# A change to a kernel

A Trainium2 kernel in raw Bass. Each change is traced through the code before it is run; then its result is given, and at the end why.

## The inputs

From the reference program:

~~~python
kernel_name = 'mk_recurrent_d1_jaxref_r4_314db7'
~~~

The reference program's inputs, by name, type and shape:

~~~text
L0_attn_hidden_states: float32 [16, 1024, 256]
L0_attn_Wq: float32 [256, 256]
L0_attn_Wk: float32 [256, 256]
L0_attn_Wv: float32 [256, 256]
L0_attn_Wb: float32 [256, 4]
L0_attn_wq_conv: float32 [256, 4]
L0_attn_wk_conv: float32 [256, 4]
L0_attn_wv_conv: float32 [256, 4]
L0_attn_fir_long: float32 [4, 64, 64]
L0_attn_fir_short: float32 [4, 64, 5]
L0_attn_Wg1: float32 [272, 256]
L0_attn_bg1: float32 [256]
L0_attn_Wg2: float32 [256, 4]
L0_attn_bg2: float32 [4]
L0_attn_logit_temp: float32 [1]
L0_attn_conv_res_logit: float32 [4]
L0_attn_Wres: float32 [256, 4]
L0_attn_bres: float32 [4]
L0_attn_Wog1: float32 [264, 128]
L0_attn_bog1: float32 [128]
L0_attn_Wog2: float32 [128, 1]
L0_attn_bog2: float32 [1]
L0_attn_norm_w: float32 [64]
L0_attn_Wo: float32 [256, 256]
L0_ffn_W: float32 [256, 256]
L0_ffn_b: float32 [256]
L0_ffn_V_r: float32 [256, 32]
L0_ffn_C: float32 [256, 32]
~~~

## The kernel

This version passes the check below. Parts that the changes do not touch are left out, as marked.

~~~python
import concourse.bass as bass
from concourse import mybir
from contextlib import ExitStack
F32 = mybir.dt.float32
ALU = mybir.AluOpType
ACT = mybir.ActivationFunctionType
AX = mybir.AxisListType
P = 128
D = 256
H = 4
DH = D // H
CD = D // P
ST = 512
SUB = ST // P
# ... lines 15 to 26 left out
def build(nc, x, w, out):
    tokens = x.shape[0]
    seq = 1024
    NB = tokens // seq
    TPB = seq // P
    NT = NB * TPB
    NST = NB * 2
    def dram(name, shape):
        return nc.dram_tensor(name, shape, F32, kind="Internal").ap()
    xnT_d = dram("xnT_d", (NST, P, CD, ST))
    qkT_d = dram("qkT_d", (NST, P, 4, ST))
    k_d = dram("k_d", (NST, P, SUB, D))
    v_d = dram("v_d", (NST, P, SUB, D))
# ... lines 40 to 45 left out
    with top:
        ident = top.enter_context(nc.sbuf_tensor("ident", [P, P], F32))
        token_tab = top.enter_context(nc.sbuf_tensor("token_tab", [P, NT, 3 * H], F32))
        phase_project(nc, x, w, NB, ident, token_tab, xnT_d, qkT_d, k_d, v_d, diag_d, scale_d, pad_d)
        with nc.sbuf_tensor("time_buf", [P, NT, D], F32) as time_buf:
            phase_mix_time(nc, NB, NT, TPB, time_buf, v_d, s_d, diag_d, scale_d, inv_d, pad_d)
            if out is not None:
                phase_recur(nc, x, w, out, NB, TPB, NT, ident, token_tab, time_buf,
                            xnT_d, qkT_d, k_d, v_d, s_d, inv_d)
def phase_project(nc, x, w, NB, ident, token_tab, xnT_d, qkT_d, k_d, v_d, diag_d, scale_d, pad_d):
    NST = NB * 2
    x_v = x.rearrange("(n s p) d -> n p s d", s=SUB, p=P)
    ctx = ExitStack()
    with ctx:
        def sb(name, shape):
            return ctx.enter_context(nc.sbuf_tensor(name, shape, F32))
        def sem(name):
            return ctx.enter_context(nc.semaphore(name))
# ... lines 64 to 66 left out
        w_small = sb("w_small", [P, CD, 2 * H])
# ... lines 68 to 75 left out
        pad = sb("pad", [P, CD, 2, PAD])
        xin = pair("xin", [P, SUB, D])
        xn = pair("xn", [P, SUB, D])
        xnT = pair("xnT", [P, CD, ST])
        pre = pair("pre", [P, NM, KC - 1 + ST])
        acc = pair("acc", [P, NM, ST])
        qkvT = pair("qkvT", [P, NM, ST])
        sq = sb("sq", [P, 4, ST])
        k_tok = pair("k_tok", [P, SUB, D])
        v_tok = pair("v_tok", [P, SUB, D])
        gram = pair("gram", [P, SUB, H, P])
        bn = sb("bn", [P, SUB, 6])
        mv = pair("mv", [P, SUB, 2])
        var_eps = pair("var_eps", [P, SUB])
        rstd = pair("rstd", [P, SUB])
        small = sb("small", [P, SUB, 4 * H])
        tanh_half = sb("tanh_half", [P, SUB, 2 * H])
        sig = sb("sig", [P, SUB, 2 * H])
        inv_k2 = sb("inv_k2", [P, SUB, H])
        scale_tok = sb("scale_tok", [P, SUB, H])
        scale_T = pair("scale_T", [SUB * H, P])
        bank = [ctx.enter_context(nc.psum_tensor(f"bank{i}", [P, 512], F32)) for i in range(8)]
        x_bank, kv_bank, proj_bank, gram_bank, small_bank = bank[0], bank[1:3], bank[3:5], bank[5:7], bank[7]
        small_ps = small_bank[:, 0:SUB * 4 * H].rearrange("p (s c) -> p s c", s=SUB)
        scale_ps = small_bank[0:SUB * H, 256:256 + P]
        weights_in = sem("weights_in")
        late_in = sem("late_in")
        ident_ready = sem("ident_ready")
        consts_ready = sem("consts_ready")
        zeros_ready = sem("zeros_ready")
        pad_out = sem("pad_out")
        static_step = sem("static_step")
        x_in = [sem(f"x_in{i}") for i in range(2)]
        ln_step = sem("ln_step")
        rstd_ready = sem("rstd_ready")
        xn_ready = sem("xn_ready")
        x_turned = sem("x_turned")
        x_evac = sem("x_evac")
        projected = sem("projected")
        proj_free = sem("proj_free")
        halo_ready = sem("halo_ready")
        tap_step = sem("tap_step")
        act_ready = sem("act_ready")
        qkvT_free = sem("qkvT_free")
        sq_ready = sem("sq_ready")
        kv_turned = sem("kv_turned")
        kv_free = sem("kv_free")
# ... lines 123 to 128 stand in the diff
        tanh_done = sem("tanh_done")
        scale_turned = sem("scale_turned")
        scale_evac = sem("scale_evac")
        stored_xnT, stored_qkT, stored_kv, stored_diag = (
            [sem(f"stored_{what}{i}") for i in range(2)] for what in ("xnT", "qkT", "kv", "diag"))
        waits_passed = sem("waits_passed1")
        LN_STEPS, SMALL_STEPS, TAP_STEPS = 2 * SUB + 1, 4, (KC - 1) * NM
        DIAG_DMAS = NBLK + 1
        block = ctx.enter_context(nc.Block())
        def over(eng, body):
            body(0, False)
            with eng.Fori(0, NB - 3) as i:
                body(i + 1, False)
            body(NB - 2, False)
# ... lines 143 to 148 stand in the diff
            for u in range(2):
                for stored in (stored_xnT, stored_qkT, stored_kv, stored_diag):
                    sp.sem_inc(stored[u], 16)
            for m, (name, half) in enumerate((("Wk", 0), ("Wq", 0), ("Wk", 1), ("Wq", 1), ("Wv", 0), ("Wv", 1))):
                sp.dma_start(w_qkv[:, :, m * P:(m + 1) * P],
                             w[name].rearrange("(c p) n -> p c n", p=P)[:, :, half * P:(half + 1) * P])\
                    .then_inc(weights_in, 16)
            for m, (name, half) in enumerate((("wk", 0), ("wq", 0), ("wk", 1), ("wq", 1), ("wv", 0), ("wv", 1))):
                sp.dma_start(taps[:, m, :], w[name][half * P:(half + 1) * P, :]).then_inc(weights_in, 16)
            sp.dma_start(w_small[:, :, 0:H], w["Wb"].rearrange("(c p) n -> p c n", p=P)).then_inc(weights_in, 16)
            sp.dma_start(w_small[:, :, H:2 * H], w["Wres"].rearrange("(c p) n -> p c n", p=P)).then_inc(weights_in, 16)
            sp.wait_ge(zeros_ready, 3)
            sp.dma_start(small_bias[:, 3 * H:4 * H], w["bres"].partition_broadcast(P)).then_inc(late_in, 16)
            sp.dma_start(static_tmp[:, :], w["res_logit"].partition_broadcast(P)).then_inc(late_in, 16)
            for c in range(CD):
                sp.dma_start(pad[:, c, 0, P - 1:P - 1 + FL], w["fir_long"][c * P:(c + 1) * P, :]).then_inc(late_in, 16)
                sp.dma_start(pad[:, c, 1, P - 1:P - 1 + FS], w["fir_short"][c * P:(c + 1) * P, :]).then_inc(late_in, 16)
            sp.wait_ge(late_in, 16 * (2 + 2 * CD))
            for c in range(CD):
                for kind in range(2):
                    sp.dma_start(pad_d[c * P:(c + 1) * P, kind],
                                 pad[:, c, kind:kind + 1, :].broadcast_to([P, BLK, PAD])).then_inc(pad_out, 16)
            def body(b, last):
                for u in range(2):
                    n = b * 2 + u
                    sp.wait_ge(x_evac, n * 2 + 2)
                    sp.dma_start(xnT_d[bass.ds(n, 1)].rearrange("a p c t -> p (a c) t"), xnT[u][:, :, :])\
                        .then_inc(stored_xnT[u], 16)
                    sp.wait_ge(act_ready, n * 3 + 2)
                    sp.dma_start(qkT_d[bass.ds(n, 1)].rearrange("a p c t -> p (a c) t"), qkvT[u][:, 0:4, :])\
                        .then_inc(stored_qkT[u], 16)
                    sp.wait_ge(gram_free, n * H + H + 2)
                    for c in range(NBLK):
                        rows = (u * NBLK + c) * SUB * H
                        sp.dma_start(
                            diag_d[bass.ds(b, 1), rows:rows + SUB * H].rearrange("a r i j -> i (a r) j"),
                            gram[u][c * BLK:(c + 1) * BLK, :, :, c * BLK:(c + 1) * BLK]
                            .rearrange("i s h j -> i (s h) j")).then_inc(stored_diag[u], 16)
                    sp.wait_ge(kv_free, n * 4 + 4 + 2)
                    sp.dma_start(v_d[bass.ds(n, 1)].rearrange("a p s d -> p (a s) d"), v_tok[u][:, :, :])\
# ... lines 189 to 193 left out
            def store_scale(n, b, u):
                sp.wait_ge(scale_evac, n + 2)
                sp.sem_inc(waits_passed, 1)
                half = scale_d[bass.ds(b, 1), u * P // 2:(u + 1) * P // 2]
                sp.dma_start(half.rearrange("a (c r) i -> r (a c) i", c=NBLK),
                             scale_T[u][:, :].rearrange("r (c i) -> r c i", c=NBLK)).then_inc(stored_diag[u], 16)
            over(sp, body)
            store_scale(NST - 1, NB - 1, 1)
            for u in range(2):
                sp.wait_ge(stored_xnT[u], 16 * NB + 16)
                sp.wait_ge(stored_qkT[u], 16 * NB + 16)
                sp.wait_ge(stored_kv[u], 32 * NB + 16)
                sp.wait_ge(stored_diag[u], 16 * DIAG_DMAS * NB + 16)
            sp.wait_ge(pad_out, 16 * 2 * CD)
        @block.gpsimd
        def _(pool):
            for u in range(2):
                pool.dma_start(xin[u][:, :, :], x_v[u]).then_inc(x_in[u], 16)
            pool.memset(ident[:, :], 0.0).then_inc(ident_ready, 1)
            pool.wait_ge(ident_ready, 1)
            pool.affine_select(out=ident[:, :], in_=ident[:, :], compare_op=ALU.not_equal, fill=1.0,
                               base=0, pattern=[[-1, P]], channel_multiplier=1).then_inc(ident_ready, 1)
            pool.memset(small_exp[:, :, 0:H], 0.5)
            pool.memset(small_exp[:, :, H:2 * H], -0.5)
            pool.memset(inv_e[:, :], 1.0 / E_CONST)
            pool.memset(ln_exp[:, :], -0.5).then_inc(consts_ready, 1)
            pool.wait_ge(consts_ready, 1)
            pool.wait_ge(late_in, 16 * (2 + 2 * CD))
            pool.tensor_tensor(static_gate[:, :], inv_e[:, :], static_tmp[:, :], ALU.pow)\
                .then_inc(static_step, 1)
            def rstd_of(n, u):
                pool.wait_ge(ln_step, n * LN_STEPS + LN_STEPS)
                pool.tensor_tensor(rstd[u][:, :], var_eps[u][:, :], ln_exp[:, :], ALU.pow).then_inc(rstd_ready, 1)
            def load_x(n, u):
                pool.wait_ge(xn_ready, n - 1)
                pool.dma_start(xin[u][:, :, :], x_v[bass.ds(n, 1)].rearrange("a p s d -> p (a s) d"))\
                    .then_inc(x_in[u], 16)
            def norms(n):
                pool.wait_ge(small_sb, n + 2)
                pool.tensor_tensor(token_tab[:, bass.ds(n * SUB, SUB), 0:2 * H], small[:, :, 0:2 * H],
                                   small_exp[:, :, :], ALU.pow).then_inc(pow_ready, 1)
# ... lines 235 to 244 stand in the diff
                    pool.wait_ge(act_ready, n * 3 + 2)
                    pool.tensor_tensor(sq[:, :, :], qkvT[u][:, 0:4, :], qkvT[u][:, 0:4, :], ALU.mult)\
                        .then_inc(sq_ready, 1)
# ... lines 248 to 253 stand in the diff
        def _(dve):
            dve.sem_inc(small_sb, 1)
            dve.memset(pad[:, :, :, :], 0.0).then_inc(zeros_ready, 2)
            dve.memset(small_bias[:, 0:2 * H], L2_EPS)
            dve.memset(small_bias[:, 2 * H:3 * H], 0.0).then_inc(zeros_ready, 1)
            dve.memset(pre[0][:, :, 0:KC - 1], 0.0)
            dve.memset(head_ones[:, :], 0.0).then_inc(zeros_ready, 1)
            dve.wait_ge(zeros_ready, 4)
            dve.memset(head_ones[0:DH, 0:1], 1.0)
            dve.memset(head_ones[DH:P, 1:2], 1.0).then_inc(zeros_ready, 1)
            dve.wait_ge(static_step, 1)
            dve.tensor_scalar(static_tmp[:, :], static_gate[:, :], 1.0, None, ALU.add).then_inc(static_step, 1)
            dve.wait_ge(static_step, 2)
            dve.reciprocal(static_gate[:, :], static_tmp[:, :]).then_inc(static_step, 1)
            dve.wait_ge(static_step, 3)
            dve.wait_ge(weights_in, 16 * n_early)
            def statistics(n, b, u):
                dve.wait_ge(x_in[u], b * 16 + 16)
                if not isinstance(n, int) or n > 1:
                    dve.wait_ge(rstd_ready, n - 1)
                for s in range(SUB):
                    dve.bn_stats(bn[:, s, :], xin[u][:, s, :]).then_inc(ln_step, 1)
                dve.wait_ge(ln_step, n * LN_STEPS + SUB)
                dve.sem_inc(waits_passed, 1)
                for s in range(SUB):
                    dve.bn_aggr(mv[u][:, s, :], bn[:, s, :]).then_inc(ln_step, 1)
                dve.wait_ge(ln_step, n * LN_STEPS + 2 * SUB)
                dve.tensor_scalar(var_eps[u][:, :], mv[u][:, :, 1], LN_EPS, None, ALU.add).then_inc(ln_step, 1)
            def normalize(n, u):
                dve.wait_ge(rstd_ready, n + 1)
                if not isinstance(n, int) or n > 1:
                    dve.wait_ge(x_turned, n * 2 - 2)
                for s in range(SUB):
                    ins = dve.tensor_scalar(xn[u][:, s, :], xin[u][:, s, :], mv[u][:, s, 0:1], rstd[u][:, s:s + 1],
                                            ALU.subtract, ALU.mult)
                ins.then_inc(xn_ready, 1)
            def convolve(n, b, u, between):
                if u == 1:
                    dve.wait_ge(proj_free, n * NM + NM + 2)
                    dve.tensor_copy(pre[1][:, :, 0:KC - 1], pre[0][:, :, ST:ST + KC - 1]).then_inc(halo_ready, 1)
                    dve.wait_ge(halo_ready, b + 1)
                for j in range(KC - 1):
                    if j == KC - 2 and between:
                        between()
                    for m in range(NM):
                        if j:
                            dve.wait_ge(tap_step, n * TAP_STEPS + (j - 1) * NM + m + 1)
                        else:
                            dve.wait_ge(proj_free, n * NM + m + 1 + 2)
                        dve.scalar_tensor_tensor(acc[u][:, m, :], pre[u][:, m, j:j + ST], taps[:, m, j:j + 1],
                                                 acc[u][:, m, :], ALU.mult, ALU.add).then_inc(tap_step, 1)
            def take_small(n):
                dve.wait_ge(small_ready, n + 2)
                dve.tensor_tensor(small[:, :, :], small_ps,
                                  small_bias[:, :].unsqueeze(1).broadcast_to([P, SUB, 4 * H]),
                                  ALU.add).then_inc(small_sb, 1)
            def scalars(n):
                base = n * SMALL_STEPS
                dve.wait_ge(small_sb, n + 2)
                dve.reciprocal(inv_k2[:, :, :], small[:, :, 0:H]).then_inc(small_step, 1)
                dve.wait_ge(tanh_done, n + 1)
                dve.tensor_scalar(sig[:, :, :], tanh_half[:, :, :], 0.5, 0.5, ALU.mult, ALU.add).then_inc(small_step, 1)
                dve.wait_ge(small_step, base + 2)
                dve.tensor_tensor(token_tab[:, bass.ds(n * SUB, SUB), 2 * H:3 * H], sig[:, :, H:2 * H],
                                  static_gate[:, :].unsqueeze(1).broadcast_to([P, SUB, H]), ALU.mult)\
                    .then_inc(small_step, 1)
                dve.tensor_tensor(scale_tok[:, :, :], sig[:, :, 0:H], inv_k2[:, :, :], ALU.mult)\
                    .then_inc(small_step, 1)
                dve.wait_ge(pow_ready, n + 1)
# ... lines 323 to 338 stand in the diff
        @block.scalar
        def _(act):
            act.sem_inc(kv_free, 2)
            act.sem_inc(proj_free, 2)
            act.sem_inc(gram_free, 2)
            act.sem_inc(qkvT_free, 2)
            act.sem_inc(scale_evac, 1)
            act.wait_ge(weights_in, 16 * n_early)
            def tanh_of(n):
                act.wait_ge(small_sb, n + 2)
                act.activation(tanh_half[:, :, :], small[:, :, 2 * H:4 * H], ACT.Tanh, scale=0.5)\
                    .then_inc(tanh_done, 1)
            def take_scales(n, u):
                act.wait_ge(scale_turned, n + 1)
# ... lines 353 to 359 stand in the diff
                    act.activation(xnT[u][:, c, :], x_bank[:, :], ACT.Copy).then_inc(x_evac, 1)
            def evacuate_proj(n, b, u, between):
                if not isinstance(n, int) or n > 1:
                    act.wait_ge(tap_step, (n - 1) * TAP_STEPS)
                    if u == 0:
                        act.wait_ge(halo_ready, b)
                for m in range(NM):
                    if m >= NM // 2:
                        between(m - NM // 2)
                    act.wait_ge(projected, n * NM + m + 1)
                    act.activation(pre[u][:, m, KC - 1:KC - 1 + ST], proj_bank[m % 2][:, :], ACT.Copy)
                    act.activation(acc[u][:, m, :], proj_bank[m % 2][:, :], ACT.Identity,
                                   scale=taps[:, m, KC - 1:KC]).then_inc(proj_free, 1)
            def body(b, last):
                for u in range(2):
                    n = b * 2 + u
                    def silu(j):
                        if j == 0:
                            if not first(n):
                                tanh_of(n - 1)
                            act.wait_ge(qkvT_free, n + 1)
                            act.wait_ge(stored_qkT[u], b * 16 + 16)
                        act.wait_ge(tap_step, n * TAP_STEPS + 2 * NM + 2 * j + 2)
                        act.activation(qkvT[u][:, 2 * j:2 * j + 2, :], acc[u][:, 2 * j:2 * j + 2, :], ACT.Silu)\
                            .then_inc(act_ready, 1)
                    if last and u == 1:
# ... lines 386 to 392 stand in the diff
                        act.wait_ge(gram_ready, n * H + h + 1)
                        act.activation(gram[u][:, :, h, :], gram_bank[h % 2][:, :].rearrange("p (s i) -> p s i", s=SUB),
                                       ACT.Copy).then_inc(gram_free, 1)
                    act.wait_ge(stored_kv[u], b * 32 + 16)
                    for j, (dst, s) in enumerate(((v_tok, 0), (v_tok, 2), (k_tok, 0), (k_tok, 2))):
                        act.wait_ge(kv_turned, n * 4 + j + 1)
                        act.activation(dst[u][:, s:s + 2, :], kv_bank[j % 2][:, :].rearrange("p (s d) -> p s d", s=2),
# ... lines 400 to 407 stand in the diff
        @block.tensor
        def _(pe):
            pe.sem_inc(small_ready, 1)
            pe.wait_ge(ident_ready, 2)
            pe.wait_ge(zeros_ready, 5)
            pe.wait_ge(weights_in, 16 * n_early)
            def turn_scales(n):
# ... lines 415 to 428 stand in the diff
                    pe.wait_ge(proj_free, n * NM + m + 1)
                    for c in range(CD):
                        ins = pe.matmul(proj_bank[m % 2][:, :], w_qkv[:, c, m * P:(m + 1) * P], xnT[u][:, c, :],
                                        start=(c == 0), stop=(c == CD - 1))
                    ins.then_inc(projected, 1)
# ... lines 434 to 441 stand in the diff
                        rows = slice((h % 2) * DH, (h % 2) * DH + DH)
                        pe.wait_ge(gram_free, n * H + h + 1)
                        for s in range(SUB):
                            kT = qkvT[u][rows, 2 * (h // 2), s * P:(s + 1) * P]
                            ins = pe.matmul(gram_bank[h % 2][:, s * P:(s + 1) * P], kT, kT, start=True, stop=True)
                        ins.then_inc(gram_ready, 1)
                    for j, (m0, step, s0) in enumerate(((4, 1, 0), (4, 1, 2), (0, 2, 0), (0, 2, 2))):
                        pe.wait_ge(kv_free, n * 4 + j + 1)
                        for s in range(2):
                            for c in range(CD):
                                ins = pe.transpose(kv_bank[j % 2][:, s * D + c * P:s * D + (c + 1) * P],
                                                   qkvT[u][:, m0 + step * c, (s0 + s) * P:(s0 + s + 1) * P], ident[:, :])
                        ins.then_inc(kv_turned, 1)
# ... lines 455 to 475 stand in the diff
    GC = 4
    GROUPS = D // GC
    SC = 32
    GPS = SC // GC
    PB = 2
    ctx = ExitStack()
    with ctx:
        def sb(name, shape):
            return ctx.enter_context(nc.sbuf_tensor(name, shape, F32))
        def sem(name):
            return ctx.enter_context(nc.semaphore(name))
        toep = [sb(f"toep{i}", [P, GC, 2, WT]) for i in range(2)]
        short = [sb(f"short{i}", [P, NT, SC]) for i in range(2)]
        lower = [sb(f"lower{i}", [P, PB, BLK, BLK]) for i in range(2)]
        scale = [sb(f"scale{i}", [P, PB, BLK]) for i in range(2)]
        inv = sb("inv", [P, PB, BLK, BLK])
        prod = sb("prod", [P, PB, BLK * BLK // 4])
        bank = [ctx.enter_context(nc.psum_tensor(f"mix_bank{i}", [P, 512], F32)) for i in range(4)]
        long_bank, short_bank = bank[0:2], bank[2:4]
        v_in = sem("v_in")
        toep_in = [sem(f"toep_in{i}") for i in range(2)]
        conv_ready = sem("conv_ready")
        conv_free = sem("conv_free")
        short_out = [sem(f"short_out{i}") for i in range(2)]
        lower_in = [sem(f"lower_in{i}") for i in range(2)]
        inv_step = sem("inv_step")
        inv_out = [sem(f"inv_out{i}") for i in range(2)]
        INV_STEPS = 3 + 2 * (BLK - 1) + 1
        block = ctx.enter_context(nc.Block())
        @block.sync
        def _(sp):
            pad_rows = pad_d.rearrange("d k r t -> (d k) (r t)")
            NCH = max(1, v_d.shape[0] // 8)
            for i in range(0, v_d.shape[0], NCH):
                sp.dma_start(time_buf[:, i * SUB:(i + NCH) * SUB, :].rearrange("p (n s) d -> p n (s d)", s=SUB),
                             v_d[i:i + NCH].rearrange("n p s d -> p n (s d)")).then_inc(v_in, 16)
            with sp.Fori(0, GROUPS // 2) as i:
                for u in range(2):
                    g = i * 2 + u
# ... lines 515 to 576 left out
        def _(act):
            act.sem_inc(conv_free, 4)
            for half in range(2):
                act.sem_inc(short_out[half], 16)
# ... lines 581 to 601 left out
        def _(pe):
            pe.sem_inc(conv_ready, 2)
# ... lines 604 to 620 left out
def phase_recur(nc, x, w, out, NB, TPB, NT, ident, token_tab, time_buf, xnT_d, qkT_d, k_d, v_d, s_d, inv_d):
    NP = NT // 2
    NST = NT // SUB
    SHORT_T, LONG_T, V_T, DELTA_T, OUT_T = range(5)
# ... lines 625 to 628 left out
    with ctx:
        def sb(name, shape):
            return ctx.enter_context(nc.sbuf_tensor(name, shape, F32))
        def pair(name, shape):
            return [sb(f"{name}{i}", shape) for i in range(2)]
        def sem(name):
            return ctx.enter_context(nc.semaphore(name))
# ... lines 636 to 652 left out
        keep = sb("keep", [P, NST])
# ... lines 654 to 662 left out
        xnT = pair("xnT3_", [P, CD, 2 * P])
# ... lines 664 to 697 left out
        bank = [ctx.enter_context(nc.psum_tensor(f"rec_bank{i}", [P, 512], F32)) for i in range(8)]
# ... lines 699 to 775 left out
        def after(A, steps=1):
            r, n, u = A
            if isinstance(r, int):
# ... lines 779 to 788 left out
        def since(eng, semaphore, value):
            if not isinstance(value, int) or value > 0:
# ... lines 791 to 800 left out
        def _(sp):
# ... lines 802 to 849 left out
            def load_xnT(n, u):
                sp.dma_start(xnT[u][:, :, :], xnT_d[bass.ds(n, 1), :, :, 2 * P * u:2 * P * u + 2 * P]
                             .rearrange("a p c t -> p (a c) t")).then_inc(xnT_in[u], 16)
            def passed():
                sp.sem_inc(loads_begun, 1)
# ... lines 855 to 965 left out
        def _(dve):
# ... lines 967 to 975 left out
            dve.memset(keep[:, 1:NST:2], 0.0).then_inc(setup_step, 1)
# ... lines 977 to 1032 left out
            def input_sums(A, t):
                r, n, u = A
                if t == SHORT_T:
                    dve.wait_ge(s_in[u], 16 * n + 16)
                if t == V_T:
                    dve.wait_ge(v_in[u], 16 * n + 16)
                head_sums(tensor_of(r, u, t), t, in_step, sq_in, 3 * r + t + 1, (u + t + 1) % 2, ssq[:, t, :])
# ... lines 1040 to 1068 left out
            def gate_features(r, u):
# ... lines 1070 to 1079 left out
                dve.tensor_tensor(og_feat[u][:, :, 1, :], feat_raw[:, :, V_T, :],
# ... lines 1081 to 1128 left out
            def mix(B):
# ... lines 1130 to 1132 left out
                for i, t in enumerate((LONG_T, DELTA_T, V_T)):
                    for a in range(2):
                        if i:
                            dve.wait_ge(mix_step, r * MIX_STEPS + 2 * i - 1 + a)
                        src = v_mix if t == V_T else tensor_of(r, u, t)
# ... lines 1138 to 1166 left out
            def fuse(r, u):
                dve.wait_ge(proj_ready, r + 1)
                dve.scalar_tensor_tensor(gate[u][:, :, :], out_ps, 0.5, gate[u][:, :, :], ALU.mult, ALU.mult)\
                    .then_inc(fused, 1)
            def iteration(A, B, C, D_):
                if A:
                    residual(A[0], 0, 0)
                if D_:
                    output_gate(D_[0], D_[2])
                if B:
                    delta_sums(B)
                if A:
                    residual(A[0], 0, 1)
                if D_:
                    output_scale(D_[0])
                if B:
                    gate_features_start(B[0])
                if A:
                    mask(A[0], 0)
                    residual(A[0], 0, 2)
                if B:
                    gate_features(B[0], B[2])
                if C:
                    mix_sums(C)
                if A:
                    residual(A[0], 0, 3)
                if C:
                    ffn_gate(C[0], C[2])
                if A:
                    grow_state(*A, 0)
                    take_delta(A[0], A[2], 0)
                if C:
                    output_features(C)
                if A:
                    residual(A[0], 1, 0)
                    input_sums(A, SHORT_T)
                    residual(A[0], 1, 1)
                    mask(A[0], 1)
                if B:
                    softmax_start(B[0])
# ... lines 1207 to 1212 stand in the diff
                    softmax(B[0])
                if A:
                    residual(A[0], 1, 3)
# ... lines 1216 to 1222 stand in the diff
                    mix(B)
            over(dve, iteration)
        @block.scalar
        def _(act):
            act.wait_ge(setup_step, 4)
            act.activation(temp[:, 3:4], temp[:, 2:3], ACT.Ln).then_inc(ln_ready, 1)
            act.wait_ge(setup_step, SETUP_STEPS)
            def take_gram(r, a):
                T = 2 * r + a
                act.wait_ge(scores_ready, 2 * T + 2)
                for e in range(2):
                    act.activation(gram[:, :, :].rearrange("p (c e) t -> p c e t", e=2)[:, :, e, :],
                                   score_bank[e][:, :].rearrange("p (c g t) -> p c g t", c=CD, g=2)[:, :, 0, :],
                                   ACT.Copy).then_inc(gram_sb, 1)
            def take_y(r, a, b):
                T = 2 * r + a
                rows = slice(b * BLK, (b + 1) * BLK)
                act.wait_ge(y_ready, 4 * T + b + 1)
                act.activation(y[rows, :], y_ps[rows, :], ACT.Copy).then_inc(y_sb, 1)
            def magnitudes(src, squares_at, t, done, count):
                for a in range(2):
                    ins = act.activation(squares[squares_at][:, a, :], src[:, a, :], ACT.Abs,
                                         accum_out=feat_raw[:, a, t, 2:3])
                ins.then_inc(done, 1)
                act.wait_ge(done, count)
                if t == LONG_T:
                    act.sem_inc(copies_begun, 1)
            def square_input(A, t):
                r, n, u = A
                if t == SHORT_T:
                    since(act, stat_step, r * STAT_STEPS)
                    act.wait_ge(s_in[u], 16 * n + 16)
                elif t == LONG_T:
                    since(act, mixsum_step, (r - 1) * MIXSUM_STEPS)
                    act.sem_inc(copies_begun, 1)
                else:
                    act.wait_ge(in_step, r * IN_STEPS + 2)
                    act.wait_ge(v_in[u], 16 * n + 16)
                src = (short[u][:, :, :], time_buf[:, bass.ds(2 * r, 2), :], v_tok[u][:, :, :])[t]
                magnitudes(src, (u + t + 1) % 2, t, abs_in, 3 * r + t + 1)
                act.activation(squares[(u + t + 1) % 2][:, :, :], src, ACT.Square).then_inc(sq_in, 1)
# ... lines 1264 to 1287 left out
                act.activation(gate[u][:, :, :], out_ps, ACT.Tanh, scale=0.5).then_inc(tanh_ready, 1)
            def output_feats(r):
                act.wait_ge(og_turned, r + 1)
                act.activation(og_featT[:, :], featT_ps[0:2 * NSTAT, :], ACT.Copy).then_inc(og_featT_sb, 1)
            def output_hidden(r):
                act.wait_ge(og_hid_ready, r + 1)
                act.activation(og_hidden[:, :], og_bank[:, 0:2 * P], ACT.Gelu, bias=b_og1[:, :]).then_inc(og_hid_sb, 1)
            def take_oT(r):
                act.wait_ge(oT_ready, r + 1)
                act.activation(oT[:, :, :], out_ps, ACT.Copy).then_inc(oT_sb, 1)
            def iteration(A, B, C, D_):
                if A:
                    take_gram(A[0], 0)
                if B:
                    square_delta(B)
                if A:
                    take_y(A[0], 0, 0)
                if C:
                    square_mix(C)
                if A:
                    take_y(A[0], 0, 1)
                    take_y(A[0], 0, 2)
                if C:
                    ffn_tanh(C[0], C[2])
                if A:
                    take_y(A[0], 0, 3)
                if B:
                    take_features(B[0])
                if A:
                    square_input(A, SHORT_T)
                    take_gram(A[0], 1)
                if D_:
                    take_oT(D_[0])
                if A:
                    take_y(A[0], 1, 0)
                if B:
                    gate_hidden(B[0])
                if C:
                    output_feats(C[0])
# ... lines 1327 to 1337 stand in the diff
        def _(pe):
            pe.wait_ge(setup_in, 16 * N_SETUP)
            for c in range(CD):
                ins = pe.matmul(hid_ps[:, c, :], hidden[0:32, 0, c * P:(c + 1) * P], hidden[0:32, 1, :],
                                start=True, stop=True)
            ins.then_inc(lowrank_ready, 1)
            pe.wait_ge(setup_step, SETUP_STEPS)
            def scores(A, a, e):
                r, n, u = A
                T = 2 * r + a
                if e == 0:
                    if a == 0:
                        pe.wait_ge(a_in[u], 16 * (2 + NBLK) * (n + 1))
                    since(pe, gram_sb, 2 * T)
                    since(pe, attn_sb, 2 * T)
                rows = slice(e * DH, (e + 1) * DH)
                for c in range(CD):
                    ins = pe.matmul(score_bank[e][:, c * 2 * P:(c + 1) * 2 * P].rearrange("p (g t) -> p g t", g=2),
                                    qkT[u][rows, 2 * c, a * P:(a + 1) * P],
                                    qkT[u][rows, 2 * c:2 * c + 2, a * P:(a + 1) * P], start=True, stop=True)
                ins.then_inc(scores_ready, 1)
            def from_state(A, a):
                r, n, u = A
                T = 2 * r + a
                since(pe, state_step, n * STATE_STEPS + 2 * (2 * u + a))
                for c in range(CD):
                    ins = pe.matmul(pred_ps[:, c * P:(c + 1) * P], qkT[u][:, 2 * c, a * P:(a + 1) * P],
                                    state[:, c, :], start=(c == 0), stop=True, skip_group_check=True)
                ins.then_inc(pred_ready, 1)
                since(pe, delta_ready, T)
                for c in range(CD):
                    pe.matmul(o_ps[:, c * P:(c + 1) * P], qkT[u][:, 2 * c + 1, a * P:(a + 1) * P],
                              state[:, c, :], start=(c == 0), stop=True, skip_group_check=True)
            def solve(A, a, b):
                r, n, u = A
                rows = slice(b * BLK, (b + 1) * BLK)
                pe.wait_ge(resid_ready, 4 * (2 * r + a) + b + 1)
                pe.sem_inc(waits_passed, 1)
                for h in range(H):
# ... lines 1377 to 1379 left out
            def use(A, a, b):
# ... lines 1381 to 1385 left out
                pe.sem_inc(waits_passed, 1)
# ... lines 1387 to 1402 left out
            def hidden_xn(B, m):
# ... lines 1404 to 1407 left out
                for c in range(CD):
                    pe.matmul(hid_ps[:, m, :], w_g1[:, c, m * P:(m + 1) * P], xnT[u][:, c, :],
                              start=(m == 0 and c == 0), stop=True, skip_group_check=True)
            def turn_features(r):
                pe.wait_ge(stat_step, r * STAT_STEPS + 8)
                if not isinstance(r, int) or r > 1:
                    pe.wait_ge(og_step, (r - 2) * OG_STEPS + 1)
                for a in range(2):
                    ins = pe.transpose(featT_ps[0:4 * NSTAT, a * P:(a + 1) * P],
                                       feat[:, a, :, :].rearrange("p t k -> p (t k)"), ident[:, :])
# ... lines 1418 to 1432 left out
            def ffn(C, a):
# ... lines 1434 to 1436 left out
                for c in range(CD):
                    pe.matmul(out_ps[:, a, :], xnT[u][:, c, a * P:(a + 1) * P], w_ffn[:, c, :],
# ... lines 1439 to 1442 left out
            def output_xn(r, u):
                since(pe, og_hid_sb, r)
                for c in range(CD):
                    ins = pe.matmul(og_bank[:, 0:2 * P], w_og1[:, c, :], xnT[u][:, c, :], start=(c == 0), stop=True,
                                    skip_group_check=True)
                ins.then_inc(og_xn_ready, 1)
            def turn_output_features(r, u):
                pe.wait_ge(outf_step, r * OUTF_STEPS + OUTF_STEPS)
                for a in range(2):
                    ins = pe.transpose(featT_ps[0:2 * NSTAT, a * P:(a + 1) * P],
                                       og_feat[u][:, a, :, :].rearrange("p t k -> p (t k)"), ident[:, :])
# ... lines 1454 to 1458 left out
            def output_logit(r):
                pe.wait_ge(og_hid_sb, r + 1)
                pe.wait_ge(gate_step, (min(r + 1, NP - 1) if isinstance(r, int) else r + 1) * GATE_STEPS + 1)
# ... lines 1462 to 1465 left out
            def turn_output(r, u):
                pe.wait_ge(normed, r + 1)
                pe.wait_ge(gate_ready, min(r + 2, NP) if isinstance(r, int) else r + 2)
                for c in range(CD):
                    for a in range(2):
                        ins = pe.transpose(out_ps[:, c, a * P:(a + 1) * P], mixed[u][:, a, c * P:(c + 1) * P],
                                           ident[:, :])
# ... lines 1473 to 1584 left out
~~~

## The check

Each version is built for the chip and then run in the instruction-level simulator with its race detector on. The run must end, and the outputs must be finite and agree with the reference within bounds. A version can fail by a data race, a semaphore race, a deadlock, NaN or inf, wrong values, a read of memory that it has not written, or a refusal by the build. The simulator fills memory that was never written with NaN and refuses most reads of bytes that still belong to an earlier tile. The race detector takes semaphore waits and drains, with what follows from them, as order. Queue order serves between TensorE's matmuls and transposes, except in the row-tile case below; on another engine it does not order a compute instruction's write after an earlier compute instruction's read, whatever the distance. It also counts as data races, when nothing orders them, two engines on one PSUM bank and 32-partition quadrant, reads included; two matmuls from different row tiles of one tiling mode into one bank and quadrant; and two Pool instructions in which different Q7 cores both read or both write the same 16 partitions, the cores being counted from each operand's start partition. A wait on an engine's compute instruction covers its earlier compute instructions. Most reads of SBUF or PSUM bytes last written under another tensor's name are refused, padding included.

## Change 1, to the kernel above

~~~diff
--- before.py
+++ after.py
@@ -123,6 +123,7 @@
         gram_ready = sem("gram_ready")
         gram_free = sem("gram_free")
         small_ready = sem("small_ready")
+        xnT_used = sem("xnT_used")
         small_sb = sem("small_sb")
         small_step = sem("small_step")
         pow_ready = sem("pow_ready")
@@ -143,6 +144,8 @@
             body(NB - 1, True)
         def first(n):
             return isinstance(n, int) and n == 0
+        def exists(n):
+            return not isinstance(n, int) or n < NST
         n_early, n_late = NM + NM + 2, 4
         @block.sync
         def _(sp):
@@ -235,10 +238,10 @@
             def body(b, last):
                 for u in range(2):
                     n = b * 2 + u
-                    if not last:
-                        rstd_of(n + 2, u)
-                    if not isinstance(n, int) or n + 3 < NST:
-                        load_x(n + 3, 1 - u)
+                    if exists(n + 3):
+                        rstd_of(n + 3, 1 - u)
+                    if exists(n + 4):
+                        load_x(n + 4, u)
                     if not first(n):
                         norms(n - 1)
                     pool.wait_ge(small_ready, n + 1)
@@ -248,6 +251,8 @@
             rstd_of(0, 0)
             rstd_of(1, 1)
             load_x(2, 0)
+            load_x(3, 1)
+            rstd_of(2, 0)
             over(pool, body)
             norms(NST - 1)
         @block.vector
@@ -323,16 +328,18 @@
             def body(b, last):
                 for u in range(2):
                     n = b * 2 + u
-                    if not (last and u == 1):
-                        normalize(n + 1, 1 - u)
-                    if not last:
-                        statistics(n + 2, b + 1, u)
+                    if exists(n + 2):
+                        normalize(n + 2, u)
+                    if exists(n + 3):
+                        statistics(n + 3, b + 1 + u, 1 - u)
                     convolve(n, b, u, None if first(n) else lambda: take_small(n - 1))
                     if not first(n):
                         scalars(n - 1)
             statistics(0, 0, 0)
             normalize(0, 0)
             statistics(1, 0, 1)
+            normalize(1, 1)
+            statistics(2, 1, 0)
             over(dve, body)
             take_small(NST - 1)
             scalars(NST - 1)
@@ -353,7 +360,7 @@
                 act.activation(scale_T[u][:, :], scale_ps, ACT.Copy).then_inc(scale_evac, 1)
             def evacuate_x(n, b, u):
                 if not isinstance(n, int) or n > 1:
-                    act.wait_ge(small_ready, n)
+                    act.wait_ge(xnT_used, n - 1)
                     act.wait_ge(stored_xnT[u], b * 16 + 16)
                 for c in range(CD):
                     act.wait_ge(x_turned, n * 2 + c + 1)
@@ -386,7 +393,6 @@
                         for j in range(NM // 2):
                             silu(j)
                     else:
-                        evacuate_x(n + 1, b + u, 1 - u)
                         evacuate_proj(n + 1, b + u, 1 - u, silu)
                     act.wait_ge(stored_diag[u], b * 16 * DIAG_DMAS + 16)
                     for h in range(H):
@@ -400,8 +406,11 @@
                                        ACT.Copy).then_inc(kv_free, 1)
                     if not first(n):
                         take_scales(n - 1, 1 - u)
+                    if exists(n + 2):
+                        evacuate_x(n + 2, b + 1, u)
             evacuate_x(0, 0, 0)
             evacuate_proj(0, 0, 0, lambda j: None)
+            evacuate_x(1, 0, 1)
             over(act, body)
             tanh_of(NST - 1)
             take_scales(NST - 1, 1)
@@ -415,14 +424,14 @@
                 pe.wait_ge(small_step, n * SMALL_STEPS + SMALL_STEPS)
                 pe.transpose(scale_ps, scale_tok[:, :, :].rearrange("p s h -> p (s h)"), ident[:, :])\
                     .then_inc(scale_turned, 1)
-            def turn_x(n, u):
-                pe.wait_ge(xn_ready, n + 1)
-                for c in range(CD):
-                    if not isinstance(n, int) or n * 2 + c > 0:
-                        pe.wait_ge(x_evac, n * 2 + c)
-                    for s in range(SUB):
-                        ins = pe.transpose(x_bank[:, s * P:(s + 1) * P], xn[u][:, s, c * P:(c + 1) * P], ident[:, :])
-                    ins.then_inc(x_turned, 1)
+            def turn_x(n, u, c):
+                if c == 0:
+                    pe.wait_ge(xn_ready, n + 1)
+                if not isinstance(n, int) or n * 2 + c > 0:
+                    pe.wait_ge(x_evac, n * 2 + c)
+                for s in range(SUB):
+                    ins = pe.transpose(x_bank[:, s * P:(s + 1) * P], xn[u][:, s, c * P:(c + 1) * P], ident[:, :])
+                ins.then_inc(x_turned, 1)
             def project(n, u):
                 pe.wait_ge(x_evac, n * 2 + 2)
                 for m in range(NM):
@@ -434,8 +443,7 @@
             def body(b, last):
                 for u in range(2):
                     n = b * 2 + u
-                    if not (last and u == 1):
-                        turn_x(n + 1, 1 - u)
+                    if exists(n + 1):
                         project(n + 1, 1 - u)
                     pe.wait_ge(act_ready, n * 3 + 3)
                     for h in range(H):
@@ -455,21 +463,26 @@
                     if not first(n):
                         turn_scales(n - 1)
                         pe.wait_ge(scale_evac, n + 1)
+                    for s in range(SUB):
+                        for c in range(CD):
+                            ins = pe.matmul(small_ps[:, s, 2 * H:4 * H], xnT[u][:, c, s * P:(s + 1) * P],
+                                            w_small[:, c, :], start=(c == 0), stop=(c == CD - 1))
+                    ins.then_inc(xnT_used, 1)
                     pe.wait_ge(sq_ready, n + 1)
                     for s in range(SUB):
+                        if s % 2 == 0 and exists(n + 2):
+                            turn_x(n + 2, u, s // 2)
                         for c in range(CD):
                             for kind in range(2):
                                 ins = pe.matmul(small_ps[:, s, kind * H + 2 * c:kind * H + 2 * c + 2],
                                                 sq[:, 2 * c + kind, s * P:(s + 1) * P], head_ones[:, :],
                                                 start=True, stop=True)
-                    ins.then_inc(qkvT_free, 1)
-                    for s in range(SUB):
-                        for c in range(CD):
-                            ins = pe.matmul(small_ps[:, s, 2 * H:4 * H], xnT[u][:, c, s * P:(s + 1) * P],
-                                            w_small[:, c, :], start=(c == 0), stop=(c == CD - 1))
                     ins.then_inc(small_ready, 1)
-            turn_x(0, 0)
+            for c in range(CD):
+                turn_x(0, 0, c)
             project(0, 0)
+            for c in range(CD):
+                turn_x(1, 1, c)
             over(pe, body)
             turn_scales(NST - 1)
 def phase_mix_time(nc, NB, NT, TPB, time_buf, v_d, s_d, diag_d, scale_d, inv_d, pad_d):
@@ -1207,6 +1220,7 @@
                 if A:
                     input_sums(A, LONG_T)
                     residual(A[0], 1, 2)
+                    input_sums(A, V_T)
                 if D_:
                     fuse(D_[0], D_[2])
                 if B:
@@ -1216,7 +1230,6 @@
                 if C:
                     output_gate_start(C[0])
                 if A:
-                    input_sums(A, V_T)
                     grow_state(*A, 1)
                     take_delta(A[0], A[2], 1)
                 if B:
@@ -1327,11 +1340,11 @@
                 if A:
                     square_input(A, LONG_T)
                     take_y(A[0], 1, 1)
+                    square_input(A, V_T)
                     take_y(A[0], 1, 2)
                 if C:
                     output_hidden(C[0])
                 if A:
-                    square_input(A, V_T)
                     take_y(A[0], 1, 3)
             over(act, iteration)
         @block.tensor
~~~

### Trace

1. Hunks in order.
- Semaphores: `xnT_used` is added.
- `exists(n)` is added, comparing with `NST`.
- Pool body: `rstd_of(n + 3, 1 - u)` and `load_x(n + 4, u)`, one sub-tile earlier; touches `rstd`, `xin`, `x_in`.
- Pool prologue: `load_x(3, 1)`, `rstd_of(2, 0)` added.
- DVE body and prologue: `normalize(n + 2)`, `statistics(n + 3)`; touches `xn`, `mv`, `bn`, `var_eps`.
- ACT: `evacuate_x` waits on `xnT_used` instead of `small_ready`, and moves to the end of the body for n+2.
- PE: `turn_x` takes `c`; transposes into `x_bank` sit inside the small loop; the `w_small` matmuls go first and raise `xnT_used`; the line raising `qkvT_free` goes; `small_ready` is raised after the `head_ones` matmuls.
- Recur phase: `input_sums(A, V_T)` and `square_input(A, V_T)` move earlier.

2. Prologue, Pool against DVE. Does it close a cycle? `load_x(2, 0)` waits `xn_ready` 1, from `normalize(0)`, which needs `rstd_ready` 1. `load_x(3, 1)` waits `xn_ready` 2, from `normalize(1)`, which needs `rstd_ready` 2 from `rstd_of(1, 1)`, already issued. `rstd_of(2, 0)` waits `ln_step` 3*9 = 27, from `statistics(2, 1, 0)`, which waits `x_in[0]` 32, the second load. Every producer precedes its consumer, so there is no cycle here.

3. Is `bn`, a single buffer, overwritten while `bn_aggr` still reads it? Before `statistics(2)` comes `normalize(1)` with `dve.wait_ge(rstd_ready, 2)`; Pool raised that after `ln_step` 18, covering every `bn_aggr` of sub-tile 1. In the body `normalize(n + 2)` waits `rstd_ready` n+3 before `statistics(n + 3)`, the same way. `mv[0]` in `statistics(2)` is rewritten after `normalize(0)` read it: `x_in[0]` 32 depends on `load_x(2)`, which waited `xn_ready` 1. These rewrites are ordered.

4. `rstd[1 - u]` is written by `rstd_of(n + 3)`. Its last reader is `normalize(n + 1)`. Pool passed `load_x(n + 3)` earlier, which waits `xn_ready` n+2, that is, `normalize(n + 1)` finished. For n=0 this is `load_x(3, 1)` with 2. `load_x(n + 4, u)` waits n+3, so `normalize(n + 2)` has read `xin[u]`. `statistics(3, 1, 1)` waits `x_in[1]` 32 and `statistics(4, 2, 0)` waits `x_in[0]` 48; both match the load counts.

5. `xn[u]`: `normalize(2)` waits `x_turned` 2, raised by both `turn_x(0, 0, c)`. Generally 2(n+2)-2 = 2n+2 covers `turn_x(n)`. The rewrite waits for the read.

6. PE and ACT on `x_bank` and `xnT`, n=0. `turn_x(1, 1, 0)` waits `x_evac` 2 and c=1 waits 3; ACT supplies these in `evacuate_x(0)` and `evacuate_x(1)`. In body 0, `turn_x(2, 0, 0)` waits `xn_ready` 3 and `x_evac` 4. `turn_x(2, 0, 1)` waits `x_evac` 5, from `evacuate_x(2, 1, 0)` at the end of ACT body 0. That one waits `xnT_used` 1, raised before the small loop, and `stored_xnT[0]` 32, the preload plus the first store. The wait on `xnT_used` covers the earlier `project(0)` and the `w_small` reads, since a wait on an engine's compute instruction covers its earlier compute instructions. For n=1, `evacuate_x(3)` comes after `take_scales(0, 0)`, whose transpose PE issued before `xnT_used`. No cycle shows.

7. Small bank. The `w_small` matmuls now write columns 2H:4H before `sq_ready`. Could DVE still read `small_ps` of n-1? For n=1, `turn_scales(0)` waits `small_step` 4, which follows `take_small(0)`, and `pe.wait_ge(scale_evac, 2)` covers ACT's read of `scale_ps`. Do the later `start=True` matmuls spoil these columns? The PSUM page of the Trainium skill says that the flag clears bits over the bank and quadrants, not data; each accumulating pair is complete by then, so its values stay.

8. Now the removed line `ins.then_inc(qkvT_free, 1)`. Which waits went with it? In ACT's `silu`, unchanged: `act.wait_ge(qkvT_free, n + 1)` for j == 0. The initial value is `act.sem_inc(qkvT_free, 2)`. Trips: n=0 needs 1, n=1 needs 2, n=2 needs 3.

9. Does another line raise it? In the new PE body the increments are `projected`, `gram_ready`, `kv_turned`, `xnT_used`, `small_ready`, plus `x_turned` and `scale_turned` in helpers. In Pool's body the `sq` product raises `sq_ready`. ACT raises `act_ready`, `proj_free`, `gram_free`, `kv_free`, `x_evac`, `scale_evac`, `tanh_done`. DVE raises none of that name. The left-out lines 189 to 193 on the sync queue sit between the `v_d` store and `store_scale`. Could they hold an increment? The old version raised the count once per sub-tile on PE; a second source there would make the count run ahead of `n + 1`, and no printed line suggests one. The total stays 2.

10. Is n=2 reached? `over` runs `body(0)`, a loop, `body(NB - 2)` and `body(NB - 1)`, so `NB` is at least 4 for distinct trips and `NST` at least 8. Sub-tile 2 is u=0 of b=1. ACT, in `evacuate_proj(3, 1, 1, silu)`, calls `between(0)` at m=3, giving `silu(0)` with n=2: `tanh_of(1)` passes, then `qkvT_free >= 3` never comes.

11. Who is held then? ACT cannot raise `act_ready` to 7. PE in body n=2 stops at `pe.wait_ge(act_ready, 9)`, or in `project(3)` for lack of `proj_free`. Pool waits `act_ready` 8 before its `sq`. DVE later waits `small_ready` 4 in `take_small(2)`. All of these queue behind ACT, and ACT waits on a count that nobody raises.

12. Remaining place: the recur phase. `square_input(A, V_T)` waits `in_step` for the earlier SHORT_T, and DVE runs SHORT_T and LONG_T before V_T; `take_y(.., 1, 1)` before it rests on `residual(.., 1, 1)`, earlier on DVE. The body of `head_sums` is left out. Execution does not get that far in any case.

13. Weighing: buffer reuse in sub-tiles 0 and 1 traced as ordered, so no race is expected before the stall. The lost `qkvT_free` increment is certain on every schedule and is met at sub-tile 2 of the projection phase. The forecast is a deadlock with ACT stuck on `qkvT_free >= 3`.

Verdict before the run: it deadlocks (chance of passing: 3 in 100).

### Result

The version deadlocked.

~~~text
DeadlockException: Deadlock detected!
simulate(): machine quiescent with 15 timeline(s) still parked — deadlock:
  The program has branches, so an instruction said to be still to come may never run.
  Core 0: ACT is stuck at I-8630 (FusedRegOps, just before kernel.py:390): qkvT_free (Sem119) is 2 and must be >= 3. Everything found on this core that adds to it has run; ACT I-1174 (EventSemaphore, just before kernel.py:367) is the last in program order.
  Core 0: PE is stuck at I-2012 (Matmult, kernel.py:440): proj_free (Sem115) is 23 and must be >= 24. ACT I-1329 (Activation, kernel.py:378) adds 1 on each pass of its loop, and ACT is stuck in that loop at I-8630; 29 more instructions would add to it.
  Core 0: DVE is stuck at I-845 (TensorCopy, kernel.py:298): proj_free (Sem115) is 23 and must be >= 26. ACT I-1329 (Activation, kernel.py:378) adds 1 on each pass of its loop, and ACT is stuck in that loop at I-8630; 29 more instructions would add to it.
  Core 0: SP is stuck at I-8588 (FusedRegOps, just before kernel.py:181): act_ready (Sem118) is 6 and must be >= 8. ACT I-1351 (Activation, kernel.py:390) would add 1, but comes 2 
~~~

## Trying a fix

Steps 8 and 10 found this: ACT is held at `qkvT_free` 2, needing 3, in `silu(0)` of sub-tile 2. The repair must supply one PE increment per sub-tile behind `sq_ready`, so that it covers both PE's reads and Pool's reads of `qkvT[u]`.

~~~diff
--- before.py
+++ after.py
@@ -478,4 +478,6 @@
                                                 sq[:, 2 * c + kind, s * P:(s + 1) * P], head_ones[:, :],
                                                 start=True, stop=True)
+                        if s == 0:
+                            ins.then_inc(qkvT_free, 1)
                     ins.then_inc(small_ready, 1)
             for c in range(CD):
~~~

The `s == 0` matmul follows the gram matmuls, the `kv_bank` transposes and the wait on `sq_ready`, so its increment makes `qkvT_free` n + 3 after sub-tile n, as before the change. Only PE adds after the initial 2, so counts stay ordered. The last matmul keeps `small_ready` alone. The main risk is a second fault in the recur phase, where moving the V_T steps rests on left-out lines for `squares` and `in_step`. Chance of passing: 82 in 100.

The patched version passed the check.

The run confirms that the deadlock is gone and that no second fault shows, also with the V_T moves beside left-out lines; it was not run on a chip. The patch cures the fault and gives up none of the change. "The repair must supply one PE increment" is too strong: `tanh_of(n - 1)` already orders `silu` behind PE's body n - 1, so dropping the wait would do by the printed lines.

## Why change 1 failed

The deciding rule, from the code and the message: a wait for a count that the initial value and all the increments together never reach does not end.

Before the change, the increment sat on the last `head_ones` matmul, behind `pe.wait_ge(sq_ready, n + 1)`, so the count told ACT that PE and Pool had finished reading `qkvT[u]`. A chip would hang too: the Trainium skill's page on debugging hangs lists unsatisfiable semaphore waits as a cause.

The trace in hindsight. Steps 8 to 10 decided it: the lost increment, the needs of 1, 2 and 3, and `silu(0)` of sub-tile 2 reached at m = 3 of `evacuate_proj(3, ...)`.

Step 11 is false in "DVE later waits `small_ready` 4 in `take_small(2)`": DVE stops sooner, at the start of `convolve(3)`, where `proj_free` is 23 and must be 26. Its either/or for PE is settled by the message as `project(3)`, at m = 5.

Step 9 leaned on an inference about left-out lines of the sync queue; the message settles it, since everything found that adds to the semaphore has run. Step 12 left `head_sums` unread; the patched version keeps those moves and passes. The trace named no second fault, and the run shows none.

To carry over. When a change moves or rewrites instructions and a `then_inc` is lost, list every remaining wait on that semaphore and count, from the initial value, the first trip that it can no longer satisfy.
